# A change to a kernel

A Trainium2 kernel in Tile. Each change is traced through the code before it is run; then its result is given, and at the end why.

## The inputs

From the reference program:

~~~python
kernel_name = 'mk_conv_preact_d4_conv_nhwc96_7db3f0'
~~~

The reference program's inputs, by name, type and shape:

~~~text
x: float32 [8, 48, 48, 96]
L0_conv_in_proj_w: float32 [384, 96]
L0_conv_conv_w: float32 [192, 1, 3, 3]
L0_conv_conv_b: float32 [192]
L0_conv_x_proj_weight: float32 [4, 38, 192]
L0_conv_dt_projs_weight: float32 [4, 192, 6]
L0_conv_dt_projs_bias: float32 [4, 192]
L0_conv_A_logs: float32 [768, 16]
L0_conv_Ds: float32 [768]
L0_conv_out_norm_w: float32 [192]
L0_conv_out_norm_b: float32 [192]
L0_conv_out_proj_w: float32 [96, 192]
L1_conv_W1: float32 [384, 96]
L1_conv_b1: float32 [384]
L1_conv_W2: float32 [96, 384]
L1_conv_b2: float32 [96]
L1_conv_coef: float32 [384, 3]
L2_conv_in_w: float32 [4, 96, 384]
L2_conv_conv_w: float32 [4, 192, 4]
L2_conv_conv_b: float32 [4, 192]
L2_conv_xproj_w: float32 [4, 192, 38]
L2_conv_dt_w: float32 [4, 6, 192]
L2_conv_dt_b: float32 [4, 192]
L2_conv_A_log: float32 [4, 192, 16]
L2_conv_Dp: float32 [4, 192]
L2_conv_outp_w: float32 [4, 192, 96]
L2_conv_out_w: float32 [384, 96]
L2_conv_out_b: float32 [96]
L3_conv_in_proj_w: float32 [384, 96]
L3_conv_conv_w: float32 [192, 1, 3, 3]
L3_conv_conv_b: float32 [192]
L3_conv_x_proj_w: float32 [4, 38, 192]
L3_conv_dt_projs_w: float32 [4, 192, 6]
L3_conv_dt_projs_b: float32 [4, 192]
L3_conv_A_logs: float32 [768, 16]
L3_conv_Ds: float32 [768]
L3_conv_ln_g: float32 [192]
L3_conv_ln_b: float32 [192]
L3_conv_out_proj_w: float32 [96, 192]
~~~

## The kernel

This version passes the check below.

~~~python
from contextlib import ExitStack
import numpy as np
import concourse.bass as bass
import concourse.tile as tile
from concourse import mybir
from concourse._compat import with_exitstack
F32 = mybir.dt.float32
AF = mybir.ActivationFunctionType
ALU = mybir.AluOpType
PSUM = bass.MemoryType.PSUM
DRAM = bass.MemoryType.DRAM
H, W, C = 48, 48, 96
L = H * W
DH = 96
NS = 16
NK = 4
R = 6
NBC = 2 * NS + R
P = 128
SEG = 48
BLKS = [(0, 10), (10, 10), (20, 10), (30, 10), (40, 8)]
BMAX = 480
WMAX = BMAX + 1
NG = 8
ORDER = [(0, sg) for sg in range(4)] + [(1, sg) for sg in range(3, -1, -1)]
LOAD_BC = (2, 3, 6, 7)
LOAD_DD = (3, 4)
NBUF = 6
UP = 96
UG = 73
UR = 7
NM = 3
FAR = 1e30
CH = 96
ON_POOL = {1: 1, 3: 2, 5: 1, 7: 2}
DIRS_SS = [(False, False), (True, False), (False, True), (True, True)]
DIRS_L2 = [(False, False), (False, True), (True, False), (True, True)]
def seq(t, col):
    if len(t.shape) == 2:
        return t.rearrange("p (h w) -> p w h" if col else "p (h w) -> p h w", w=W)
    return t.rearrange("p a (h w) -> p a w h" if col else "p a (h w) -> p a h w", w=W)
def rows(t, n):
    return t[:, :n].rearrange("p (r s) -> p r s", s=SEG)
class Block:
    def __init__(self, job, k, blk, first, last, rev):
        self.job, self.k, self.blk, self.first, self.last, self.rev = job, k, blk, first, last, rev
        self.r0, self.nr = BLKS[blk]
        self.n = self.nr * SEG
    def columns(self, restart):
        self.m = self.n + (0 if restart else 1)
        self.col = None if restart else self.n if self.rev else 0
        at = 0 if restart or self.rev else 1
        self.at = slice(at, at + self.n)
@with_exitstack
def vss_stack_kernel(ctx: ExitStack, tc: tile.TileContext, i: dict, out: bass.AP):
    nc = tc.nc
    nb = i["x"].shape[0]
    ctx.enter_context(tc.manual_schedule())
    const = ctx.enter_context(tc.tile_pool(name="const", bufs=1))
    dram = ctx.enter_context(tc.tile_pool(name="dram", bufs=1, space=DRAM))
    small = ctx.enter_context(tc.tile_pool(name="small", bufs=1))
    def images(name):
        return [dram.tile([C, L], F32, tag=f"{name}{b}", name=f"{name}{b}") for b in range(nb)]
    x1, x2, x3 = images("x1"), images("x2"), images("x3")
    def weights(pool, names):
        w = {}
        for name in names:
            shape = list(i[name].shape)
            w[name] = pool.tile(shape, F32, tag=f"w_{name}", name=f"w_{name}")
            nc.sync.dma_start(w[name], i[name])
        return w
    wc = weights(const, ("gmat", "ident", "red"))
    eps5 = const.tile([P, 1], F32, tag="eps5", name="eps5")
    nc.gpsimd.memset(eps5, 1e-5)
    ones = const.tile([DH, 1], F32, tag="ones", name="ones")
    nc.gpsimd.memset(ones, 1.0 / (2 * DH))
    mean = const.tile([DH, DH], F32, tag="mean", name="mean")
    nc.gpsimd.memset(mean, 1.0 / (2 * DH))
    def negexp(a):
        nc.scalar.activation(a, a, AF.Exp)
        nc.scalar.mul(a, a, -1.0)
    def broadcast(pool, name):
        n = i[name].shape[1]
        t = pool.tile([DH, n], F32, tag=f"w_{name}", name=f"w_{name}")
        nc.sync.dma_start(t, i[name].to_broadcast([DH, n]))
        return t
    def group_norm(x, into, psum, behind=lambda step: step()):
        got = {}
        yield from norm_scale(x, got, psum, behind)
        for r0, nr in BLKS:
            nc.scalar.activation(into(r0, nr), x[:, r0:r0 + nr, :], AF.Identity, bias=got["shift"], scale=got["rs"])
            yield
    def norm_scale(x, got, psum, behind=lambda step: step()):
        def mean_of(v):
            def run():
                got["p"] = psum()
                nc.tensor.matmul(got["p"][:C, :1], lhsT=wc["gmat"], rhs=v, start=True, stop=True)
            behind(run)
        st = small.tile([C, 6, nc.vector.BN_STATS_DIM], F32, tag="st", name="st")
        for n in range(6):
            nc.vector.bn_stats(st[:, n, :], x[:, 8 * n:8 * n + 8, :])
            if n % 2:
                yield
        mv = small.tile([C, 2], F32, tag="mv", name="mv")
        nc.vector.bn_aggr(mv, st)
        yield
        mean_of(mv[:, 0:1])
        yield
        gm = small.tile([C, 1], F32, tag="gm", name="gm")
        nc.vector.tensor_copy(gm, got["p"][:C, :1])
        dev = small.tile([C, 1], F32, tag="dev", name="dev")
        nc.vector.tensor_sub(dev, mv[:, 0:1], gm)
        nc.vector.tensor_mul(dev, dev, dev)
        nc.vector.tensor_add(dev, dev, mv[:, 1:2])
        for _ in range(7):
            yield
        mean_of(dev)
        yield
        rs = small.tile([C, 1], F32, tag="rs", name="rs", bufs=2)
        nc.scalar.activation(rs, got["p"][:C, :1], AF.Sqrt, bias=eps5[:C])
        yield
        nc.vector.reciprocal(rs, rs)
        shift = small.tile([C, 1], F32, tag="shift", name="shift", bufs=2)
        nc.vector.scalar_tensor_tensor(shift, gm, -1.0, rs, ALU.mult, ALU.mult)
        got["rs"], got["shift"] = rs, shift
        yield
    def scans(dirs, restart, a, pools, ps, stage1, opening, done, side, tail):
        blocks = [Block(job, k, blk, n == 0, n == len(BLKS) - 1, dirs[k][1])
                  for job in range(nb) for k in range(NK)
                  for n, blk in enumerate(range(len(BLKS))[::-1 if dirs[k][1] else 1])]
        for b in blocks:
            b.columns(restart)
        turns = [(b, q) for b in blocks for q in range(NG // 2)]
        nt = len(turns)
        carry = pools["carry"].tile([P, 24], F32, tag="carry", name="carry")
        zero = pools["carry"].tile([P, 6], F32, tag="zero", name="zero")
        nc.gpsimd.memset(zero, 0.0)
        dbus, das, bps, bcs, ys = {}, {}, {}, {}, {}
        later, ends = {}, []
        free = {n: 0 for n in range(NBUF)}
        def load_dd(b, half):
            t = pools["dd"].tile([P, 3 * 2 * WMAX], F32, tag="dd", name="dd")
            nc.sync.dma_start(t[:, :6 * b.m], b.dd[half].unsqueeze(1).to_broadcast([32, 4, 6 * b.m]))
            b.got[half] = t[:, :6 * b.m].rearrange("p (g t m) -> p g t m", g=3, t=2)
        def load_bc(t):
            b, slot = blocks[t // NG], t % NG
            sg = ORDER[slot][1]
            other = t - slot + NG - 1 - slot
            n = min(free, key=lambda n: free[n])
            free[n] = other
            r = pools["bc"].tile([P, 2 * BMAX], F32, tag=f"bc{n}", name=f"bc{n}")
            rows4 = b.bcd[8 * sg:8 * sg + 8, :].rearrange("(s w) n -> s (w n)", w=2)
            nc.sync.dma_start(r[:, :2 * b.n], rows4.unsqueeze(0).to_broadcast([32, 4, 2 * b.n]))
            bcs[t] = bcs[other] = r[:, :2 * b.n].rearrange("p (w n) -> p w n", w=2)
        def copy_b(t):
            if t >= NG * len(blocks):
                return
            b, slot = blocks[t // NG], t % NG
            if slot == NG // 2:
                bps[t] = bps[t - 1]
                return
            bps[t] = ps("b", 1)
            nc.scalar.copy(bps[t][:, :b.n], bcs[t][:, 0, :b.n])
        def units(tile, b, lo, hi):
            return tile[:, lo * b.m:hi * b.m].rearrange("p (u m) -> p u m", m=b.m)
        def make_dbu(t, engine):
            if t >= NG * len(blocks):
                return
            b, slot = blocks[t // NG], t % NG
            if t // 2 not in dbus:
                dbus[t // 2] = pools["dbu"].tile([P, 6 * WMAX], F32, tag="dbu", name="dbu")
            cut = 3 - ON_POOL.get(slot, 0)
            lo, hi = (0, cut) if engine is nc.vector else (cut, 3)
            if lo == hi:
                return
            o = units(dbus[t // 2], b, 3 * (slot % 2) + lo, 3 * (slot % 2) + hi)[:, :, b.at]
            du = b.got[ORDER[slot][0]][:, lo:hi, 1, b.at]
            by = bps[t][:, :b.n] if engine is nc.vector else bcs[t][:, 0, :b.n]
            engine.tensor_mul(o, du, by.unsqueeze(1).to_broadcast([P, hi - lo, b.n]))
        def bring(t):
            if t >= nt or restart:
                return
            b, q = turns[t]
            o = units(dbus[t], b, 0, 6)[:, :, b.col]
            nc.scalar.copy(o, zero if b.first else carry[:, 6 * q:6 * q + 6])
        def make_da(t, pair):
            if t >= nt:
                return
            b, q = turns[t]
            da = ps("da", 2, 1024)
            das[t, pair] = da
            for u in (2 * pair, 2 * pair + 1):
                half, sg = ORDER[2 * q + u // 3]
                ci = half * 12 + sg * 3 + u % 3
                at = (u - 2 * pair) * b.m
                nc.scalar.activation(da[:, at:at + b.m], b.got[half][:, u % 3, 0, :], AF.Exp, scale=a[:, b.k, ci:ci + 1])
        def scan(t, pair):
            b, q = turns[t]
            da = das.pop((t, pair))[:, :2 * b.m]
            db = dbus[t][:, 2 * pair * b.m:(2 * pair + 2) * b.m]
            if b.rev:
                da, db = da[:, ::-1], db[:, ::-1]
            nc.vector.tensor_tensor_scan(db, da, db, 0.0, ALU.mult, ALU.add)
        def keep(t, sub):
            b, q = turns[t]
            if b.last or restart:
                return
            last = b.at.start if b.rev else b.at.stop - 1
            nc.scalar.copy(carry[:, 6 * q + 3 * sub:6 * q + 3 * sub + 3], units(dbus[t], b, 3 * sub, 3 * sub + 3)[:, :, last])
        def make_hc(t, sub):
            b, q = turns[t]
            n = b.n
            h = units(dbus[t], b, 3 * sub, 3 * sub + 3)[:, :, b.at]
            nc.gpsimd.tensor_mul(h, h, bcs.pop(2 * t + sub)[:, 1, :n].unsqueeze(1).to_broadcast([P, 3, n]))
        def finish(at):
            while ends:
                b, half = ends.pop()
                for n, step in done(b, half, ys.pop((b, half))):
                    later.setdefault(at + n, []).append(step)
        def reduce(t, sub):
            b, q = turns[t]
            n = b.n
            half, slot = q // 2, 2 * (q % 2) + sub
            if slot == 0:
                ys[b, half] = ps("y", 1)
                lhsT, rhs = opening(b, half)
                nc.tensor.matmul(ys[b, half][:DH, :n], lhsT=lhsT, rhs=rhs, start=True, stop=False)
            y = ys[b, half]
            hc = units(dbus[t], b, 3 * sub, 3 * sub + 3)
            for g in range(3):
                nc.tensor.matmul(y[32 * g:32 * g + 32, :n], lhsT=wc["red"], rhs=hc[:, g, b.at], start=False, stop=(slot == 3))
            if slot == 3:
                ends.append((b, half))
            if sub == 1:
                dbus.pop(t)
        steps = {}
        def plan(b, at):
            b.got = {}
            sources(b, pools)
            for n, step in stage1(b).items():
                steps.setdefault(at + n, []).append(step)
        def run(t):
            for step in steps.pop(t, []):
                step()
        for n, b in enumerate(blocks[:2]):
            plan(b, NG * (n - 2))
        for t in range(-2 * NG, 0):
            run(t)
        for half in range(2):
            load_dd(blocks[0], half)
        for t in range(4):
            load_bc(t)
        for n in range(2):
            copy_b(n)
            make_dbu(n, nc.vector)
            make_dbu(n, nc.gpsimd)
        copy_b(2)
        bring(0)
        make_da(0, 0)
        beside = None
        def aside(at):
            for step in later.pop(at, []):
                step()
            nblk, slot = at // NG + 1, at % NG
            if nblk < len(blocks):
                if slot in LOAD_BC:
                    load_bc(NG * nblk + LOAD_BC.index(slot))
                if slot in LOAD_DD:
                    load_dd(blocks[nblk], LOAD_DD.index(slot))
            next(beside, None)
            run(at)
            while tail:
                tail.pop(0)()
        for t, (b, q) in enumerate(turns):
            at, nblk = 2 * t, t // (NG // 2)
            if q == 0:
                if nblk + 2 < len(blocks):
                    plan(blocks[nblk + 2], at)
                if b.k == 0 and b.first:
                    beside = side(b.job)
            scan(t, 0)
            if t > 0:
                keep(t - 1, 1)
                make_hc(t - 1, 1)
            make_dbu(at + 2, nc.vector)
            make_da(t, 1)
            make_dbu(at + 3, nc.gpsimd)
            if t > 0:
                reduce(t - 1, 0)
            scan(t, 1)
            make_da(t, 2)
            copy_b(at + 3)
            make_dbu(at + 3, nc.vector)
            aside(at)
            keep(t, 0)
            make_hc(t, 0)
            make_da(t + 1, 0)
            if t > 0:
                reduce(t - 1, 1)
            scan(t, 2)
            copy_b(at + 4)
            bring(t + 1)
            finish(at + 1)
            aside(at + 1)
            if q == NG // 2 - 1 and b.k == NK - 1 and b.last:
                for _ in beside:
                    while tail:
                        tail.pop(0)()
        keep(nt - 1, 1)
        make_hc(nt - 1, 1)
        for sub in range(2):
            reduce(nt - 1, sub)
        finish(2 * nt)
        while later:
            for step in later.pop(min(later)):
                step()
    def scan_pools(stack):
        def pool(name, bufs, **kw):
            return stack.enter_context(tc.tile_pool(name=name, bufs=bufs, **kw))
        ps = pool("ps", 1, space=PSUM)
        def psum(tag, bufs, n=512):
            return ps.tile([P, n], F32, tag=tag, name=f"ps_{tag}", bufs=bufs)
        pools = {"dd": pool("dd", 3), "bc": pool("bc", 1), "dbu": pool("dbu", 4),
                 "carry": pool("carry", 1), "dds": pool("dds", 1), "bcl": pool("bcl", 1),
                 "dr": pool("dr", 4, space=DRAM)}
        return pools, psum
    def sources(b, pools):
        b.dd = [pools["dr"].tile([32, 6 * b.m], F32, tag=f"dd{half}_{b.n}", name=f"dd{half}") for half in range(2)]
        b.bcd = pools["dr"].tile([2 * NS, b.n], F32, tag=f"bcd_{b.n}", name="bcd")
    def store_dd(b, half):
        nc.sync.dma_start(b.dd[half].rearrange("j (g m) -> g j m", g=3), b.dds[:, half, :2 * b.m])
    def sizes(b, half):
        t = b.dds[:, half]
        return [t[:, n * b.m:(n + 1) * b.m][:, b.at] for n in range(2)]
    def make_du(b, half, u):
        n = b.n
        dt, du = sizes(b, half)
        nc.gpsimd.tensor_mul(rows(du, n), rows(dt, n), u)
        if b.col is None:
            at = SEG - 1 if b.rev else 0
            nc.gpsimd.memset(rows(dt, n)[:, :, at:at + 1], FAR)
        else:
            nc.gpsimd.memset(b.dds[:, half, :2 * b.m].rearrange("p (t m) -> p t m", t=2)[:, :, b.col:b.col + 1], FAR)
    def ss2d(l, xin, xout, b0=0):
        stack = ExitStack()
        pools, ps = scan_pools(stack)
        def pool(name, bufs, **kw):
            return stack.enter_context(tc.tile_pool(name=name, bufs=bufs, **kw))
        wt, big, zp, lnp, xio = pool("wt", 1), pool("big", 3), pool("z", 1), pool("ln", 2), pool("xio", 2)
        zdr = pool("zdr", 3, space=DRAM)
        w = weights(wt, [f"{l}_{n}" for n in ("in", "cb", "xp", "dtb", "a", "d", "nw", "nb", "out")])
        dtw = wt.tile([NBC, NK, 2, DH], F32, tag="dtw", name="dtw")
        nc.sync.dma_start(dtw[2 * NS:], i[f"{l}_dtw"])
        a = w[f"{l}_a"]
        negexp(a)
        dsum = wt.tile([DH, 2], F32, tag="dsum", name="dsum")
        nc.vector.tensor_reduce(dsum, w[f"{l}_d"], mybir.AxisListType.X, ALU.add)
        dskip = wt.tile([DH, 2, DH], F32, tag="dskip", name="dskip")
        for half in range(2):
            nc.scalar.activation(dskip[:, half, :], wc["ident"], AF.Identity, scale=dsum[:, half:half + 1])
        taps = broadcast(wt, f"{l}_cw").rearrange("p (t e) -> p t e", t=9)
        nc.vector.tensor_mul(taps, taps, w[f"{l}_in"][:, :2 * DH].unsqueeze(1).to_broadcast([DH, 9, 2 * DH]))
        wnb = wt.tile([DH, 2, C], F32, tag="wnb", name="wnb")
        for half in range(2):
            nc.scalar.activation(wnb[:, half, :], w[f"{l}_out"][:, half, :], AF.Identity, scale=w[f"{l}_nb"][:, half:half + 1])
        xpad = wt.tile([C, H + 2, W + 2], F32, tag="xpad", name="xpad")
        nc.gpsimd.memset(xpad, 0.0)
        us, yss, zs = {}, {}, {}
        def side_psum():
            return ps("side", 1)
        def front(b):
            x = xpad[:, 1:1 + H, 1:1 + W]
            yield from group_norm(x, lambda r0, nr: xpad[:, 1 + r0:1 + r0 + nr, 1:1 + W], side_psum)
        def load_x(b):
            nc.sync.dma_start(xpad[:, 1:1 + H, 1:1 + W], seq(xin[b], False))
        def conv(b):
            us[b] = big.tile([DH, 2, L], F32, tag="big", name="u")
            zs[b] = zdr.tile([DH, 2, L], F32, tag="z", name="zd")
            for r0, nr in BLKS:
                n = nr * SEG
                for half in range(2):
                    pu = side_psum()
                    for slot in range(7):
                        for tap in ((0,), (1, 2), (3,), (4, 5), (6,), (7, 8), ())[slot]:
                            dy, dx = tap // 3, tap % 3
                            nc.tensor.matmul(pu[:DH, :n], lhsT=taps[:, tap, half * DH:(half + 1) * DH],
                                             rhs=xpad[:, r0 + dy:r0 + dy + nr, dx:dx + W],
                                             start=(tap == 0), stop=(tap == 8))
                        if slot == 6:
                            pz = ps("s1", 1)
                            nc.tensor.matmul(pz[:DH, :n], lhsT=w[f"{l}_in"][:, (2 + half) * DH:(3 + half) * DH],
                                             rhs=xpad[:, 1 + r0:1 + r0 + nr, 1:1 + W], start=True, stop=True)
                        yield
                    s = slice(r0 * W, r0 * W + n)
                    nc.scalar.activation(us[b][:, half, s], pu[:DH, :n], AF.Silu, bias=w[f"{l}_cb"][:, half:half + 1])
                    z = zp.tile([DH, BMAX], F32, tag="z", name="z")
                    nc.scalar.activation(z[:, :n], pz[:DH, :n], AF.Silu)
                    yield
                    nc.sync.dma_start(zs[b][:, half, s], z[:, :n])
        def post(b):
            y = yss[b]
            var = small.tile([CH, L // CH], F32, tag="var", name="var")
            for r0, nr in BLKS:
                n = nr * SEG
                s = slice(r0 * W, r0 * W + n)
                pm = side_psum()
                for half in range(2):
                    nc.tensor.matmul(pm[:DH, :n], lhsT=mean, rhs=y[:, half, s], start=(half == 0), stop=(half == 1))
                yield
                yc = y[:, :, s]
                nc.vector.tensor_sub(yc, yc, pm[:DH, :n].unsqueeze(1).to_broadcast([DH, 2, n]))
                yield
                sq = lnp.tile([DH, 2, BMAX], F32, tag="sq", name="sq", bufs=1)
                nc.scalar.activation(sq[:, :, :n], yc, AF.Square)
                yield
                pv = side_psum()
                for c in range(n // CH):
                    for half in range(2):
                        nc.tensor.matmul(pv[:CH, c:c + 1], lhsT=sq[:, half, c * CH:(c + 1) * CH], rhs=ones,
                                         start=(half == 0), stop=(half == 1))
                yield
                nc.vector.tensor_copy(var[:, r0 * W // CH:(r0 * W + n) // CH], pv[:CH, :n // CH])
                yield
            nc.scalar.activation(var, var, AF.Sqrt, bias=eps5[:CH])
            yield
            nc.vector.reciprocal(var, var)
            yield
            for r0, nr in BLKS:
                n = nr * SEG
                s = slice(r0 * W, r0 * W + n)
                z = lnp.tile([DH, 2, BMAX], F32, tag="zin", name="zin", bufs=1)
                nc.sync.dma_start(z[:, :, :n], zs[b][:, :, s])
                xi = xio.tile([C, BMAX], F32, tag="xi", name="xi")
                nc.sync.dma_start(xi[:, :n], xin[b][:, s])
                pr = side_psum()
                for c in range(n // CH):
                    at = r0 * W // CH + c
                    nc.tensor.matmul(pr[:DH, c * CH:(c + 1) * CH], lhsT=var[:, at:at + 1].to_broadcast([CH, DH]),
                                     rhs=wc["ident"], start=True, stop=True)
                yield
                for half in range(2):
                    nc.vector.scalar_tensor_tensor(y[:, half, s], y[:, half, s], w[f"{l}_nw"][:, half:half + 1], pr[:DH, :n],
                                                   ALU.mult, ALU.mult)
                yield
                nc.gpsimd.tensor_mul(y[:, :, s], y[:, :, s], z[:, :, :n])
                po = side_psum()
                for half in range(2):
                    nc.tensor.matmul(po[:C, :n], lhsT=wnb[:, half, :], rhs=z[:, half, :n], start=(half == 0), stop=False)
                yield
                for half in range(2):
                    nc.tensor.matmul(po[:C, :n], lhsT=w[f"{l}_out"][:, half, :], rhs=y[:, half, s],
                                     start=False, stop=(half == 1))
                yield
                nc.vector.tensor_add(xi[:, :n], xi[:, :n], po[:C, :n])
                yield
                nc.sync.dma_start(xout[b][:, s], xi[:, :n])
        def side(job):
            used = 0
            more = job + 1 < nb
            if more:
                load_x(job + 1)
            if job > 0:
                for _ in range(3):
                    used += 1
                    yield
                for _ in post(job - 1):
                    used += 1
                    yield
            if more:
                for _ in front(job + 1):
                    used += 1
                    yield
                while used < 10 * NG:
                    used += 1
                    yield
                yield from conv(job + 1)
        def stage1(b):
            n = b.n
            u = seq(us[b.job], dirs[b.k][0])[:, :, b.r0:b.r0 + b.nr, :]
            got = {}
            def raw(half):
                got["p"] = ps("s1", 1)
                nc.tensor.matmul(got["p"][:DH, :n], lhsT=dtw[2 * NS:, b.k, half, :], rhs=b.bcl[2 * NS:, :n],
                                 start=True, stop=True)
            def biased(half):
                nc.scalar.activation(sizes(b, half)[0], got["p"][:DH, :n], AF.Identity,
                                     bias=w[f"{l}_dtb"][:, b.k, half:half + 1])
            def s0():
                got["p"] = ps("s1", 1)
                for half in range(2):
                    nc.tensor.matmul(got["p"][:NBC, :n], lhsT=w[f"{l}_xp"][:, b.k, half, :], rhs=u[:, half],
                                     start=(half == 0), stop=(half == 1))
            def s1():
                b.bcl = pools["bcl"].tile([NBC, BMAX], F32, tag="bcl", name="bcl")
                nc.scalar.copy(b.bcl[:, :n], got["p"][:NBC, :n])
            def s3():
                nc.sync.dma_start(b.bcd, b.bcl[:2 * NS, :n])
                b.dds = pools["dds"].tile([DH, 2, 2 * WMAX], F32, tag="dds", name="dds")
                biased(0)
            def s5():
                biased(1)
                both = b.dds[:, :, b.at]
                nc.scalar.activation(both, both, AF.Softplus)
            def du(half):
                return lambda: make_du(b, half, u[:, half])
            def store(half):
                return lambda: store_dd(b, half)
            return {0: s0, 1: s1, 2: lambda: raw(0), 3: s3, 4: lambda: raw(1), 5: s5, 6: du(0), 7: du(1),
                    NG + 1: store(0), NG + 2: store(1)}
        def so_far(b, half):
            if b.job not in yss:
                yss[b.job] = big.tile([DH, 2, L], F32, tag="big", name="ysum")
            return seq(yss[b.job][:, half], dirs[b.k][0])[:, b.r0:b.r0 + b.nr, :]
        def opening(b, half):
            if b.k == 0:
                return dskip[:, half, :], us[b.job][:, half, b.r0 * W:b.r0 * W + b.n]
            return wc["ident"], so_far(b, half)
        def done(b, half, y):
            nc.scalar.copy(so_far(b, half), rows(y[:DH], b.n))
            return []
        dirs = DIRS_SS
        load_x(0)
        for _ in front(0):
            pass
        for _ in conv(0):
            pass
        scans(dirs, False, a, pools, ps, stage1, opening, done, side, [])
        for _ in post(nb - 1):
            pass
        stack.close()
    def lines(xin, xout):
        stack = ExitStack()
        pools, ps = scan_pools(stack)
        def pool(name, bufs, **kw):
            return stack.enter_context(tc.tile_pool(name=name, bufs=bufs, **kw))
        wt, xpool, up, gp = pool("wt", 1), pool("x", 2), pool("u", 3), pool("gated", 1)
        w = weights(wt, [f"l2_{n}" for n in ("inz", "cb", "xp", "dtb", "a", "d", "outb")])
        dtw = wt.tile([NBC, NK, 2, DH], F32, tag="dtw", name="dtw")
        nc.sync.dma_start(dtw[2 * NS:], i["l2_dtw"])
        a = w["l2_a"]
        negexp(a)
        taps = broadcast(wt, "l2_cw").rearrange("p (k t e) -> p k t e", k=NK, t=4)
        diag = wt.tile([DH, NK, 2, DH], F32, tag="diag", name="diag")
        wo = wt.tile([DH, NK, 2, C], F32, tag="wo", name="wo")
        wl = {}
        for name in ("l2_outpt", "l2_out", "l2_inu"):
            shape = i[name].shape
            t = pools["dbu"].tile([P, 6 * WMAX], F32, tag="dbu", name="dbu")
            t = t[:shape[0], :int(np.prod(shape[1:]))]
            nc.sync.dma_start(t, i[name].rearrange("p k h c -> p (k h c)" if len(shape) == 4 else "p k c -> p (k c)"))
            wl[name] = t.rearrange("p (k h c) -> p k h c" if len(shape) == 4 else "p (k c) -> p k c",
                                   **dict(zip("kh", shape[1:-1])))
        for k in range(NK):
            nc.vector.tensor_mul(taps[:, k], taps[:, k], wl["l2_inu"][:, k].unsqueeze(1).to_broadcast([DH, 4, 2 * DH]))
            for half in range(2):
                nc.scalar.activation(diag[:, k, half, :], wc["ident"], AF.Identity, scale=w["l2_d"][:, k, half:half + 1])
                p = ps("s1", 2)
                nc.tensor.matmul(p[:DH, :C], lhsT=wl["l2_outpt"][:, k, half, :], rhs=wl["l2_out"][:, k, :],
                                 start=True, stop=True)
                nc.scalar.copy(wo[:, k, half, :], p[:DH, :C])
        pad, step = 3, W + 3
        xpads = []
        for n in range(2):
            t = wt.tile([C, (H + 2 * pad) * step + 2 * pad], F32, tag=f"xpad{n}", name=f"xpad{n}")
            nc.gpsimd.memset(t, 0.0)
            xpads.append(t)
        xs = {}
        def shift(t, dy, dx):
            at = (pad + dy) * step + pad + dx
            return t[:, at:at + H * step].rearrange("p (h w) -> p h w", w=step)[:, :, :W]
        def load_x(b):
            xs[b] = xpool.tile([C, L], F32, tag="x", name="x")
            nc.sync.dma_start(xs[b], xin[b])
        def front(b, behind=lambda step: step()):
            xp = xpads[b % 2]
            yield from group_norm(seq(xs[b], False), lambda r0, nr: shift(xp, 0, 0)[:, r0:r0 + nr, :], lambda: ps("s1", 2),
                                  behind)
        def stage1(b):
            n = b.n
            col, rev = dirs[b.k]
            xp = xpads[b.job % 2]
            got = {}
            def shifted(off):
                v = shift(xp, off, 0).rearrange("p h w -> p w h") if col else shift(xp, 0, off)
                return v[:, b.r0:b.r0 + b.nr, :]
            def conv(half):
                def run():
                    got["u", half] = ps("s1", 2)
                    for tap in range(4):
                        off = tap - 3 if not rev else 3 - tap
                        nc.tensor.matmul(got["u", half][:DH, :n], lhsT=taps[:, b.k, tap, half * DH:(half + 1) * DH],
                                         rhs=shifted(off), start=(tap == 0), stop=(tap == 3))
                return run
            def s2():
                b.ub = up.tile([DH, 2, BMAX], F32, tag="ub", name="ub")
                for half in range(2):
                    nc.scalar.activation(b.ub[:, half, :n], got["u", half][:DH, :n], AF.Silu,
                                         bias=w["l2_cb"][:, b.k, half:half + 1])
            def s3():
                got["p"] = ps("s1", 2)
                for half in range(2):
                    nc.tensor.matmul(got["p"][:NBC, :n], lhsT=w["l2_xp"][:, b.k, half, :], rhs=b.ub[:, half, :n],
                                     start=(half == 0), stop=(half == 1))
            def s4():
                b.bcl = pools["bcl"].tile([NBC, BMAX], F32, tag="bcl", name="bcl")
                nc.scalar.copy(b.bcl[:, :n], got["p"][:NBC, :n])
            def s5():
                s4()
                for half in range(2):
                    got[half] = ps("s1", 2)
                    nc.tensor.matmul(got[half][:DH, :n], lhsT=dtw[2 * NS:, b.k, half, :], rhs=b.bcl[2 * NS:, :n],
                                     start=True, stop=True)
            def s6():
                nc.sync.dma_start(b.bcd, b.bcl[:2 * NS, :n])
                b.dds = pools["dds"].tile([DH, 2, 2 * WMAX], F32, tag="dds", name="dds")
                for half in range(2):
                    nc.scalar.activation(sizes(b, half)[0], got[half][:DH, :n], AF.Softplus,
                                         bias=w["l2_dtb"][:, b.k, half:half + 1])
            def s7():
                for half in range(2):
                    got["z", half] = ps("s1", 2)
                    nc.tensor.matmul(got["z", half][:DH, :n], lhsT=w["l2_inz"][:, b.k, half * DH:(half + 1) * DH],
                                     rhs=shifted(0), start=True, stop=True)
                make_du(b, 0, rows(b.ub[:, 0], n))
            def s8():
                b.zb = up.tile([DH, 2, BMAX], F32, tag="zb", name="zb")
                for half in range(2):
                    nc.scalar.activation(b.zb[:, half, :n], got["z", half][:DH, :n], AF.Silu)
                make_du(b, 1, rows(b.ub[:, 1], n))
            def store(half):
                return lambda: store_dd(b, half)
            return {1: conv(0), 2: conv(1), 3: s2, 4: s3, 5: s5, 6: s6, 7: s7, 8: s8,
                    NG + 1: store(0), NG + 2: store(1)}
        def opening(b, half):
            return diag[:, b.k, half, :], b.ub[:, half, :b.n]
        gated, tail = {}, []
        def done(b, half, y):
            n = b.n
            if half == 0:
                gated[b] = gp.tile([DH, 2, BMAX], F32, tag="gated", name="gated")
            nc.vector.tensor_mul(gated[b][:, half, :n], b.zb[:, half, :n], y[:DH, :n])
            if half == 0:
                return []
            got = {}
            def project():
                got["o"] = ps("s1", 2)
                t = gated.pop(b)
                for h in range(2):
                    nc.tensor.matmul(got["o"][:C, :n], lhsT=wo[:, b.k, h, :], rhs=t[:, h, :n], start=(h == 0), stop=(h == 1))
            def add():
                xv = seq(xs[b.job], dirs[b.k][0])[:, b.r0:b.r0 + b.nr, :]
                v = rows(got["o"][:C], n)
                if b.k == 0:
                    nc.vector.scalar_tensor_tensor(xv, v, w["l2_outb"], xv, ALU.add, ALU.add)
                else:
                    nc.vector.tensor_add(xv, xv, v)
                if b.k == NK - 1 and b.last:
                    nc.sync.dma_start(xout[b.job], xs[b.job])
            return [(2, project), (3, add)]
        def side(job):
            if job + 1 < nb:
                for _ in range(NG):
                    yield
                load_x(job + 1)
                for _ in range(3 * NG + 2):
                    yield
                yield from front(job + 1, tail.append)
        dirs = DIRS_L2
        load_x(0)
        for _ in front(0):
            pass
        scans(dirs, True, a, pools, ps, stage1, opening, done, side, tail)
        stack.close()
    def spectral(xin, xout):
        stack = ExitStack()
        def pool(name, bufs, **kw):
            return stack.enter_context(tc.tile_pool(name=name, bufs=bufs, **kw))
        wt, xpool, xtp, xhp, upp, zp, row, pp, dr = (
            pool("wt", 1), pool("x", 4), pool("xt", 1), pool("xh", 1), pool("up", 2), pool("z", 1), pool("row", 2),
            pool("ps", 1, space=PSUM), pool("dr", 2, space=DRAM))
        def ps(tag, bufs):
            return pp.tile([P, 512], F32, tag=tag, name=f"ps_{tag}", bufs=bufs)
        w = weights(wt, ("l1_w1", "l1_w1h", "l1_b1", "l1_w2", "l1_b2", "l1_coef", "upt", "downt"))
        coef, w2 = w["l1_coef"], w["l1_w2"]
        w2q = wt.tile([P, NM, C], F32, tag="w2q", name="w2q")
        w2l = wt.tile([P, NM, C], F32, tag="w2l", name="w2l")
        c01 = wt.tile([P, NM], F32, tag="c01", name="c01")
        nc.vector.tensor_mul(c01, coef[:, :, 1], w["l1_b1"])
        nc.vector.tensor_add(c01, c01, coef[:, :, 0])
        for m in range(NM):
            nc.vector.tensor_scalar(w2q[:, m, :], w2[:, m, :], coef[:, m, 2:3], None, ALU.mult)
            nc.vector.tensor_scalar(w2l[:, m, :], w2[:, m, :], coef[:, m, 1:2], None, ALU.mult)
        wlin = wt.tile([C, C], F32, tag="wlin", name="wlin")
        p = ps("a", 2)
        for m in range(NM):
            nc.tensor.matmul(p[:C, :C], lhsT=w["l1_w1h"][:, m, :], rhs=w2l[:, m, :], start=(m == 0), stop=(m == NM - 1))
        nc.scalar.copy(wlin, p[:C, :C])
        p = ps("a", 2)
        for m in range(NM):
            nc.tensor.matmul(p[:C, :1], lhsT=w2[:, m, :], rhs=c01[:, m:m + 1], start=(m == 0), stop=(m == NM - 1))
        bias = wt.tile([C, 1], F32, tag="bias", name="bias")
        nc.vector.tensor_add(bias, p[:C, :1], w["l1_b2"])
        bands = [(h0, min(UR, UG - h0)) for h0 in range(0, UG, UR)]
        xs, xts, norms, ups, ydd, wls = {}, {}, {}, {}, {}, {}
        def load(b):
            if b >= nb:
                return
            xs[b] = xpool.tile([C, L], F32, tag="x", name="x")
            nc.sync.dma_start(xs[b], xin[b])
            xts[b] = xtp.tile([H, C, W], F32, tag="xt", name="xt")
            nc.sync.dma_start(xts[b], xin[b].rearrange("c (h w) -> h c w", w=W))
        def heighten(b):
            if b >= nb:
                return
            xh = xhp.tile([UG, W, C], F32, tag="xh", name="xh")
            xt = xts.pop(b)
            for n, c0 in enumerate(range(0, C, 10)):
                ncs = min(10, C - c0)
                pu = ps("a", 2)
                nc.tensor.matmul(pu[:UG, :ncs * W], lhsT=w["upt"], rhs=xt[:, c0:c0 + ncs, :], start=True, stop=True)
                o = xh[:, :, c0:c0 + ncs].rearrange("p w c -> p c w")
                v = rows(pu[:UG], ncs * W)
                if n % 2:
                    nc.scalar.copy(o, v)
                else:
                    nc.vector.tensor_copy(o, v)
                yield
            d = dr.tile([UG, W, C], F32, tag="upd", name="upd")
            nc.sync.dma_start(d, xh)
            ups[b] = upp.tile([W, UG, C], F32, tag="up", name="up")
            nc.sync.dma_start(ups[b], d.rearrange("h w c -> w h c"))
        def norm(b):
            if b >= nb:
                return
            norms[b] = {}
            yield from norm_scale(seq(xs[b], False), norms[b], lambda: ps("a", 2))
            wl = row.tile([C, C], F32, tag="wl", name="wl")
            nc.scalar.activation(wl, wlin, AF.Identity, scale=norms[b]["rs"])
            p = ps("a", 2)
            nc.tensor.matmul(p[:C, :1], lhsT=wlin, rhs=norms[b]["shift"], start=True, stop=True)
            bl = row.tile([C, 1], F32, tag="bl", name="bl")
            nc.vector.tensor_add(bl, bias, p[:C, :1])
            wls[b] = wl, bl
            yield
        def lower(b):
            if b < 0:
                return
            z = zp.tile([UG, W, C], F32, tag="z", name="z")
            nc.sync.dma_start(z, ydd.pop(b).rearrange("w h c -> h w c"))
            yield
            x, (wl, bl) = xs.pop(b), wls.pop(b)
            for w0 in range(0, W, 10):
                nw = min(10, W - w0)
                xv = seq(x, True)[:, w0:w0 + nw, :]
                po = ps("a", 2)
                nc.tensor.matmul(po[:C, :nw * H], lhsT=wl, rhs=xv, start=True, stop=False)
                for j in range(nw):
                    nc.tensor.matmul(po[:C, j * H:(j + 1) * H], lhsT=z[:, w0 + j, :], rhs=w["downt"],
                                     start=False, stop=(j == nw - 1))
                nc.vector.scalar_tensor_tensor(xv, rows(po[:C], nw * H), bl, xv, ALU.add, ALU.add)
                yield
            nc.sync.dma_start(xout[b], x)
        xus, hqs, yms = {}, {}, {}
        def widen(b, n):
            h0, nh = bands[n]
            px = ps("a", 2)
            for j in range(nh):
                nc.tensor.matmul(px[:C, j * UG:(j + 1) * UG], lhsT=ups[b][:, h0 + j, :], rhs=w["upt"], start=True, stop=True)
            xus[n] = row.tile([C, UR * UG], F32, tag="xu", name="xu")
            nc.vector.tensor_scalar(xus[n][:, :nh * UG], px[:C, :nh * UG], norms[b]["rs"], norms[b]["shift"], ALU.mult, ALU.add)
        def hidden(n):
            m7 = bands[n][1] * UG
            hqs[n] = row.tile([P, NM, UR * UG], F32, tag="hq", name="hq")
            xu = xus.pop(n)
            for m in range(NM):
                ph = ps("h", 3)
                nc.tensor.matmul(ph[:, :m7], lhsT=w["l1_w1"][:, m * P:(m + 1) * P], rhs=xu[:, :m7], start=True, stop=True)
                nc.scalar.activation(hqs[n][:, m, :m7], ph[:, :m7], AF.Square, bias=w["l1_b1"][:, m:m + 1])
        def narrow(n):
            nh = bands[n][1]
            hq = hqs.pop(n)
            yms[n] = row.tile([UG, UR * C], F32, tag="ym", name="ym")
            for part, j0 in enumerate(range(0, nh, 4)):
                j1 = min(nh, j0 + 4)
                py = ps("y", 3)
                for j in range(j0, j1):
                    for m in range(NM):
                        nc.tensor.matmul(py[:UG, (j - j0) * C:(j - j0 + 1) * C], lhsT=hq[:, m, j * UG:(j + 1) * UG],
                                         rhs=w2q[:, m, :], start=(m == 0), stop=(m == NM - 1))
                if part:
                    nc.scalar.copy(yms[n][:, j0 * C:j1 * C], py[:UG, :(j1 - j0) * C])
                else:
                    nc.vector.tensor_copy(yms[n][:, j0 * C:j1 * C], py[:UG, :(j1 - j0) * C])
        def slim(b, n):
            h0, nh = bands[n]
            ym = yms.pop(n)
            yd = row.tile([W, UR * C], F32, tag="yd", name="yd")
            for part, j0 in enumerate(range(0, nh, 4)):
                j1 = min(nh, j0 + 4)
                pd = ps("y", 3)
                nc.tensor.matmul(pd[:W, :(j1 - j0) * C], lhsT=w["downt"], rhs=ym[:, j0 * C:j1 * C], start=True, stop=True)
                if part:
                    nc.scalar.copy(yd[:, j0 * C:j1 * C], pd[:W, :(j1 - j0) * C])
                else:
                    nc.vector.tensor_copy(yd[:, j0 * C:j1 * C], pd[:W, :(j1 - j0) * C])
            nc.sync.dma_start(ydd[b][:, h0:h0 + nh, :], yd[:, :nh * C].rearrange("p (h c) -> p h c", c=C))
        load(0)
        for g in (heighten(0), norm(0)):
            for _ in g:
                pass
        load(1)
        last = len(bands) - 1
        for b in range(nb):
            ydd[b] = dr.tile([W, UG, C], F32, tag="ydd", name="ydd")
            beside = [lower(b - 1), heighten(b + 1)]
            norming = norm(b + 1)
            for n in range(-1, last + 3):
                if n + 1 <= last:
                    widen(b, n + 1)
                if 0 <= n <= last:
                    hidden(n)
                if 1 <= n <= last + 1:
                    narrow(n - 1)
                if n >= 2:
                    slim(b, n - 2)
                if n >= 0:
                    g = beside[n >= 6]
                    for _ in range(2):
                        next(g, None)
                        next(norming, None)
            for g in (*beside, norming):
                for _ in g:
                    pass
            load(b + 2)
        for _ in lower(nb - 1):
            pass
        stack.close()
    ss2d("l0", i["x"], x1)
    spectral(x1, x2)
    lines(x2, x3)
    ss2d("l3", x3, out)
def _halves(a):
    a = a.reshape(*a.shape[:-1], 2, DH)
    return np.moveaxis(a, -1, 0)
def _per_chunk(a):
    a = a.reshape(NK, 2, 3, 32, 4, 4)
    return a.transpose(3, 5, 0, 1, 4, 2).reshape(P, NK, 24)
def _bc_first(a):
    bc = a[..., R:].reshape(*a.shape[:-1], 2, NS)
    return np.concatenate([np.moveaxis(bc, -2, -1).reshape(*a.shape[:-1], 2 * NS), a[..., :R]], axis=-1)
def _filters():
    n, m = np.arange(UG, dtype=np.float64), np.arange(H, dtype=np.float64)
    lo = UP // 4
    f = np.arange(-lo, lo + 1)
    wave = np.cos(2 * np.pi * (n[:, None] / UG - 2 * m[None, :] / UP)[..., None] * f)
    up = 2.0 / UP * wave.sum(-1)
    edge = np.where(np.abs(f) == lo, 0.5, 1.0)
    down = 1.0 / UG * (wave * edge).sum(-1)
    return np.float32(up.T), np.float32(down)
def _layouts(v):
    x = v["x"]
    d = {"x": x.transpose(0, 3, 1, 2).reshape(x.shape[0], C, L)}
    for l, p, names in (
        ("l0", "L0_conv_", ("x_proj_weight", "dt_projs_weight", "dt_projs_bias", "out_norm_w", "out_norm_b")),
        ("l3", "L3_conv_", ("x_proj_w", "dt_projs_w", "dt_projs_b", "ln_g", "ln_b")),
    ):
        xp, dtw, dtb, nw, nb = (v[p + n] for n in names)
        d[f"{l}_in"] = v[p + "in_proj_w"].T
        d[f"{l}_cw"] = v[p + "conv_w"].reshape(2 * DH, 9).T.reshape(1, -1)
        d[f"{l}_cb"] = _halves(v[p + "conv_b"])
        d[f"{l}_xp"] = _bc_first(xp.reshape(NK, NBC, 2, DH).transpose(3, 0, 2, 1))
        d[f"{l}_dtw"] = dtw.reshape(NK, 2, DH, R).transpose(3, 0, 1, 2)
        d[f"{l}_dtb"] = _halves(dtb)
        d[f"{l}_a"] = _per_chunk(v[p + "A_logs"])
        d[f"{l}_d"] = _halves(v[p + "Ds"].reshape(NK, 2 * DH)).transpose(0, 2, 1)
        d[f"{l}_nw"] = _halves(nw)
        d[f"{l}_nb"] = _halves(nb)
        d[f"{l}_out"] = v[p + "out_proj_w"].reshape(C, 2, DH).transpose(2, 1, 0)
    p = "L2_conv_"
    d["l2_inu"], d["l2_inz"] = np.split(v[p + "in_w"].transpose(1, 0, 2), 2, axis=-1)
    d["l2_cw"] = v[p + "conv_w"].transpose(0, 2, 1).reshape(1, -1)
    d["l2_cb"] = _halves(v[p + "conv_b"])
    d["l2_xp"] = _bc_first(v[p + "xproj_w"].reshape(NK, 2, DH, NBC).transpose(2, 0, 1, 3))
    d["l2_dtw"] = v[p + "dt_w"].reshape(NK, R, 2, DH).transpose(1, 0, 2, 3)
    d["l2_dtb"] = _halves(v[p + "dt_b"])
    d["l2_a"] = _per_chunk(v[p + "A_log"])
    d["l2_d"] = _halves(v[p + "Dp"])
    d["l2_outpt"] = v[p + "outp_w"].reshape(NK, 2, DH, C).transpose(3, 0, 1, 2)
    d["l2_out"] = v[p + "out_w"].reshape(NK, C, C).transpose(1, 0, 2)
    d["l2_outb"] = v[p + "out_b"].reshape(C, 1)
    p = "L1_conv_"
    d["l1_w1"] = v[p + "W1"].T
    d["l1_w1h"] = v[p + "W1"].reshape(NM, P, C).transpose(1, 0, 2)
    d["l1_b1"] = v[p + "b1"].reshape(NM, P).T
    d["l1_w2"] = v[p + "W2"].T.reshape(NM, P, C).transpose(1, 0, 2)
    d["l1_b2"] = v[p + "b2"].reshape(C, 1)
    d["l1_coef"] = v[p + "coef"].reshape(NM, P, 3).transpose(1, 0, 2)
    d["upt"], d["downt"] = _filters()
    d["ident"] = np.eye(C, dtype=np.float32)
    d["gmat"] = np.kron(np.eye(32), np.full((3, 3), 1 / 3)).astype(np.float32)
    d["red"] = np.repeat(np.eye(32, dtype=np.float32), 4, axis=0)
    return {k: np.ascontiguousarray(a) for k, a in d.items()}
def kernel(**inputs):
    import concourse.bacc as bacc
    from concourse.bass_utils import run_bass_kernel_spmd
    arrays = {f"in_{k}_dram": a for k, a in _layouts({k: np.asarray(a) for k, a in inputs.items()}).items()}
    nc = bacc.Bacc("TRN2", target_bir_lowering=False, num_devices=1)
    ins = {k[3:-5]: nc.dram_tensor(k, a.shape, mybir.dt.from_np(a.dtype), kind="ExternalInput").ap()
           for k, a in arrays.items()}
    nb = arrays["in_x_dram"].shape[0]
    out = nc.dram_tensor("out_0_dram", (nb, C, L), F32, kind="ExternalOutput").ap()
    with tile.TileContext(nc) as tc:
        vss_stack_kernel(tc, ins, out)
    r = run_bass_kernel_spmd(nc, [arrays], core_ids=[0])
    y = r.results[0]["out_0_dram"]
    return np.ascontiguousarray(y.reshape(nb, C, H, W).transpose(0, 2, 3, 1))
~~~

## The check

Each version is built for the chip and then run in the instruction-level simulator with its race detector on. The run must end, and the outputs must be finite and agree with the reference within bounds. A version can fail by a data race, a semaphore race, a deadlock, NaN or inf, wrong values, a read of memory that it has not written, or a refusal by the build. The simulator fills memory that was never written with NaN and refuses most reads of bytes that still belong to an earlier tile. Tile gives a tile its slot at its first write; tiles of one tag take their slots in the order in which the code first writes them, while other ready work may be reordered; a deadlock over slots is found when the kernel is built.

## Change 1, to the kernel above

~~~diff
--- before.py
+++ after.py
@@ -29,6 +29,7 @@
 UP = 96
 UG = 73
 UR = 7
+UCUT = (slice(0, 64), slice(64, UG))
 NM = 3
 FAR = 1e30
 CH = 96
@@ -726,7 +727,8 @@
                     nc.vector.tensor_copy(o, v)
                 yield
             d = dr.tile([UG, W, C], F32, tag="upd", name="upd")
-            nc.sync.dma_start(d, xh)
+            for s in UCUT:
+                nc.sync.dma_start(d[s], xh[s])
             ups[b] = upp.tile([W, UG, C], F32, tag="up", name="up")
             nc.sync.dma_start(ups[b], d.rearrange("h w c -> w h c"))
         def norm(b):
@@ -734,11 +736,11 @@
                 return
             norms[b] = {}
             yield from norm_scale(seq(xs[b], False), norms[b], lambda: ps("a", 2))
-            wl = row.tile([C, C], F32, tag="wl", name="wl")
+            wl = row.tile([C, C], F32, tag="wl", name="wl", bufs=3)
             nc.scalar.activation(wl, wlin, AF.Identity, scale=norms[b]["rs"])
             p = ps("a", 2)
             nc.tensor.matmul(p[:C, :1], lhsT=wlin, rhs=norms[b]["shift"], start=True, stop=True)
-            bl = row.tile([C, 1], F32, tag="bl", name="bl")
+            bl = row.tile([C, 1], F32, tag="bl", name="bl", bufs=3)
             nc.vector.tensor_add(bl, bias, p[:C, :1])
             wls[b] = wl, bl
             yield
@@ -746,8 +748,11 @@
             if b < 0:
                 return
             z = zp.tile([UG, W, C], F32, tag="z", name="z")
-            nc.sync.dma_start(z, ydd.pop(b).rearrange("w h c -> h w c"))
-            yield
+            d = ydd.pop(b).rearrange("w h c -> h w c")
+            for s in UCUT:
+                nc.sync.dma_start(z[s], d[s])
+            for _ in range(12):
+                yield
             x, (wl, bl) = xs.pop(b), wls.pop(b)
             for w0 in range(0, W, 10):
                 nw = min(10, W - w0)
@@ -812,8 +817,7 @@
         last = len(bands) - 1
         for b in range(nb):
             ydd[b] = dr.tile([W, UG, C], F32, tag="ydd", name="ydd")
-            beside = [lower(b - 1), heighten(b + 1)]
-            norming = norm(b + 1)
+            beside = [lower(b - 1), heighten(b + 1), norm(b + 1)]
             for n in range(-1, last + 3):
                 if n + 1 <= last:
                     widen(b, n + 1)
@@ -823,12 +827,9 @@
                     narrow(n - 1)
                 if n >= 2:
                     slim(b, n - 2)
-                if n >= 0:
-                    g = beside[n >= 6]
-                    for _ in range(2):
-                        next(g, None)
-                        next(norming, None)
-            for g in (*beside, norming):
+                for g in beside + beside:
+                    next(g, None)
+            for g in beside:
                 for _ in g:
                     pass
             load(b + 2)
~~~

### Trace

1. The diff in order.
 - `UCUT`: two slices, 0:64 and 64:73, over a first dimension of 73.
 - `heighten`: the store of `xh` into DRAM tile `d` (tag `upd`) becomes two DMAs.
 - `norm`: `wl` and `bl` in pool `row` get `bufs=3` instead of 2.
 - `lower`: the load of `z` becomes two DMAs from a rearranged `ydd`, and one yield becomes twelve.
 - Loop: `norm` joins `beside`. All three generators advance twice per trip, starting at n = -1. Buffers affected by the timing: PSUM tag `a` (2 banks), `xh`, `xt`, `up`, `z`, `x`, `upd`, `ydd`, `rs`, `shift`, `wl`, `bl`.

2. Slices. `xh` is [73, 48, 96] and `d` has the same shape, so `d[0:64]` with `xh[0:64]` is [64, 48, 96], and the second pair is [9, 48, 96]. Together they cover rows 0..72 once. The next DMA reads `d.rearrange("h w c -> w h c")`, that is, all rows, so it depends on both writes. The Trainium skill's DMA page warns that two DMAs on one queue are not ordered by the queue. The order here must come from a semaphore wait, and Tile generates it from overlapping accesses of `d`, for two producers as for one. Partition 64 as a start is also legal for a DMA, and no dimension after the first steps partitions on the SBUF side.

3. Load of `z`. `d = ydd.pop(b).rearrange("w h c -> h w c")` is [73, 48, 96]; `z[s]` and `d[s]` match. Row 63 belongs to band 9 (63..69), written by `slim(b, 9)`, which straddles no cut (64 lies inside it). Could the second DMA miss that band's write? It reads rows 64..72, which overlap bands 9 and 10, so both writes are overlapping accesses, and the first DMA also overlaps band 9. All eleven `slim` stores are issued in the previous image's trips n = 2..12. The matmul `lhsT=z[:, w0 + j, :]` spans 73 partitions and so overlaps both loads. Runs are 96 × 4 = 384 bytes; the 64-row part has 3072 runs in total, far below 65,535 per engine.

4. Trip count. `bands` comes from `range(0, 73, 7)`: 11 bands, `last` = 10. Trips are n = -1..12, 14 trips, 28 advances of each generator. Trip n carries advances 2n+3 and 2n+4.
 - `heighten`: `range(0, 96, 10)` gives 10 chunks, advances 1..10; advance 11 (n = 4) issues the stores and the `up` load.
 - `lower`: advance 1 issues the `z` loads and yields; advances 2..12 only yield; 13..17 do the five chunks (`range(0, 48, 10)`); 18 stores `x`.
 - `norm`: 1..3 `bn_stats`, 4 `bn_aggr`, 5 the first mean, 6 the copy to `gm` and the first of seven yields (6..12), 13 the second mean, 14 `Sqrt`, 15 reciprocal and shift, 16 `wl`, `p`, `bl`.

5. PSUM tag `a`: does a mean held across a yield meet too many other first writes? With two slots, a held tile allows others if no later tile needs its slot before its reader is issued. Advances 5 and 6 are both in trip n = 1. Between `norm` 5 and `norm` 6 come `lower` 6 (bare yield) and `heighten` 6 (one tile). One tile takes the other slot, even under strict rotation. The next user, `widen` of n = 2, comes after the `gm` copy. Advances 13 and 14 are both in trip n = 5. Between them come `lower` 14 (one `po`) and `heighten`, exhausted since 11. Again one. At advance 16 `p` is written and read in the same step. The delay of twelve keeps `lower` from adding a second tile at `norm` 6, and no slot cycle arises. For b = 0, `lower(-1)` returns at once; fewer tiles.

6. Is any `a` tile from the others held over a yield? `pu`, `po` and `px` are each read in the step that writes them. The accumulation group of `po` is issued without a yield between its `start=True` and its last `stop`, in its own bank; nothing clears its bits in between.

7. `wl` and `bl`. In trip n = 5, `lower` for b-1 fetches `wls.pop` at 13 and reads through 17. `norm(b + 1)` writes its pair at 16, before `lower` 17 is issued. At that point pairs b-1, b and b+1 are live: three. Two slots would have made the new write wait on a later reader; `bufs=3` gives the third, and pair b+1 reuses that of b-2, whose readers ended in the image before.

8. `rs` and `shift` have 2 slots. `norm(b + 1)` writes them at advances 14 and 15, while `widen(b, n + 1)` still reads image b's pair (up to n = 9). The new pair takes image b-1's slots, whose last readers are `widen(b-1, 10)` and the `wl` and `p` computation of that image. Both precede. `gm`, `dev`, `mv`, `st` have one slot each, and one `norm` runs at a time.

9. The larger buffers under the earlier `heighten`.
 - `xt`, one slot: `heighten(b + 1)` reads it in trips -1..3; `load(b + 2)` writes it after the trips.
 - `xh`, one slot: the new writes at trip -1 wait for the two stores of the former `xh`, issued an image earlier.
 - `up`, 2 slots: `ups[b + 1]` is first written at n = 4 while `widen` reads `ups[b]`; it takes the slot of `ups[b - 1]`, last read in the image before.
 - `z`, one slot: loaded at n = -1, its predecessor was last read by `lower` in the former image.
 - `ydd`: `slim(b, 0)` at n = 2 first writes the tile of image b; the `z` loads of b-2 were issued one image earlier.
 - `x`, 4 slots: b-1, b, b+1 in the trips, b+2 at the end.
 `xts[b + 1]` and `xs[b + 1]` exist at trip -1, from `load(1)` or the earlier `load(b + 2)`.

10. Blocking on the sync queue: the `z` loads at n = -1 wait for stores already issued; the `upd` stores at n = 4 wait for copies issued by n = 3. Neither waits on an instruction behind it. The extra space is 384 bytes plus one padded `bl` per partition. `x` 36,864, `xt`, `xh` and `z` 18,432 each, `up` 56,064 and `row` about 28,400 leave the total well below 208 KiB.

11. Values: `lower` updates `x` of b-1 only, `norm` and `heighten` read image b+1, and `widen` reads `ups[b]`. No statistic moves across an in-place update. After the loop, `lower(nb - 1)` runs its yields to the end, including the final store.

12. Weighing. No fault was found. The riskiest place is the PSUM tag `a` tile that `norm` holds from advance 13 to 14 and from 5 to 6; it has one neighbour at each. The second is the third live `wl`, closed by `bufs=3`. The forecast is a pass.

Verdict before the run: it passes the check (chance of passing: 92 in 100).

### Result

The version passed the check. It also gave the right result on a Trainium2 chip.

## Why change 1 passed

A near version deadlocked:

~~~text
DeadlockException: Deadlock detected!
Tile wl_30326 (needed by I-30327, InstActivation from kernel.py::740) is waiting for a slot of tag 'wl' (without tag= or offset=, a tile's tag is its name) of pool 'row' (bufs=2); all of that tag's slots are held by wl_29210, wl_29627.
Tile bl_30330 (needed by I-30331, InstTensorTensor from kernel.py::744) is waiting for a slot of tag 'bl' (without tag= or offset=, a tile's tag is its name) of pool 'row' (bufs=2); all of that tag's slots are held by bl_29214, bl_29631.
[cut]
~~~

From that version to this one:

~~~diff
--- before.py
+++ after.py
@@ -737,9 +737,9 @@
             norms[b] = {}
             yield from norm_scale(seq(xs[b], False), norms[b], lambda: ps("a", 2))
-            wl = row.tile([C, C], F32, tag="wl", name="wl")
+            wl = row.tile([C, C], F32, tag="wl", name="wl", bufs=3)
             nc.scalar.activation(wl, wlin, AF.Identity, scale=norms[b]["rs"])
             p = ps("a", 2)
             nc.tensor.matmul(p[:C, :1], lhsT=wlin, rhs=norms[b]["shift"], start=True, stop=True)
-            bl = row.tile([C, 1], F32, tag="bl", name="bl")
+            bl = row.tile([C, 1], F32, tag="bl", name="bl", bufs=3)
             nc.vector.tensor_add(bl, bias, p[:C, :1])
             wls[b] = wl, bl
~~~

The place most easily broken is the pair `wl`, `bl`. `lower(b - 1)` pops its pair at its advance 13 and reads it through advance 17. `norm(b + 1)` writes a new pair at its advance 16, ahead of `lower` 17 in program order, while image b's pair is still unread. Three pairs are live, and `bufs=3` gives each a slot.

The near version had `bufs=2`. Its message shows the third tile, `wl_30326`, waiting while `wl_29210` and `wl_29627` hold both slots, and `bl_30330` waiting likewise behind `bl_29214` and `bl_29631`. The message does not name the closing reader. Likely it is the fifth chunk of `lower`: its `scalar_tensor_tensor` reads the old `bl` on the vector engine, behind the `tensor_add` (I-30331) that waits for that slot.

The rule comes from the message and the code: under `manual_schedule()`, a first write must not need a slot whose last reader is issued later on the same engine.

In the original kernel two slots sufficed. `lower` read its last chunk at advance 6, in trip n = 2, while `norm` reached advance 16 in trip n = 7. The delay of twelve yields moved those readers past the new write.

The trace in hindsight. The forecast was right. Step 7 decided it: live pairs b-1, b and b+1, the write at advance 16 before `lower` 17, and `bufs=3`. The near version's message confirms that two slots deadlock.

Step 3 is false where it says band 9 "straddles no cut": rows 63..69 cross the cut at 64. The conclusion there stands, since both DMAs overlap that band's write.

Step 12 put PSUM tag `a` ahead of `wl`; the near run broke at `wl` and `bl`, and an `a` deadlock without the twelve yields is not run. The pass settles the doubts over split DMAs, slots and space, and the chip run gave the right result too. No step rested on left-out lines.

To carry over. When interleaved generators are retimed, count the tiles of each tag that are live at every new first write. Under `manual_schedule()`, if every slot is held by a tile whose last reader is issued after that write on the same engine, the build deadlocks; one more slot or a changed order can cure it.
